# A change to a kernel

A Trainium2 kernel in raw Bass. Each change is traced through the code before it is run; then its result is given, and at the end why.

## The inputs

The reference program's inputs, by name, type and shape:

~~~text
L0_attn_x: float32 [16, 256, 128]
L0_attn_W_in: float32 [384, 128]
L0_attn_W_out: float32 [128, 128]
L0_ffn_W1: float32 [8, 128, 512]
L0_ffn_b1: float32 [8, 512]
L0_ffn_W2: float32 [8, 512, 128]
L0_ffn_b2: float32 [8, 128]
L0_ffn_Wr: float32 [128, 8]
L0_ffn_br: float32 [8]
L1_attn_norm_w: float32 [128]
L1_attn_in_w: float32 [256, 128]
L1_attn_in_b: float32 [256]
L1_attn_gate_w: float32 [256, 128]
L1_attn_gate_b: float32 [256]
L1_attn_b_w: float32 [256, 256]
L1_attn_b_b: float32 [256]
L1_attn_c_w: float32 [256, 256]
L1_attn_c_b: float32 [256]
L1_attn_d_w: float32 [256, 256]
L1_attn_d_b: float32 [256]
L1_attn_out_w: float32 [128, 256]
L1_attn_out_b: float32 [128]
L1_attn_a_log: float32 [256]
L1_ffn_Wq: float32 [128, 2560]
L1_ffn_Wkv: float32 [128, 5120]
L1_ffn_Ws: float32 [128, 40]
L1_ffn_Wd: float32 [128, 40]
L1_ffn_Wo: float32 [64, 640]
L2_attn_wq: float32 [128, 64]
L2_attn_wk: float32 [128, 64]
L2_attn_wv: float32 [128, 64]
L2_attn_fcq_w: float32 [64, 1024]
L2_attn_fcq_b: float32 [1024]
L2_attn_fck_w: float32 [64, 1024]
L2_attn_fck_b: float32 [1024]
L2_attn_fcv_w: float32 [64, 1024]
L2_attn_fcv_b: float32 [1024]
L2_attn_fco_w: float32 [1024, 128]
L2_attn_fco_b: float32 [128]
L2_ffn_Wg: float32 [128, 8]
L2_ffn_W1: float32 [8, 128, 256]
L2_ffn_b1: float32 [8, 256]
L2_ffn_W2: float32 [8, 256, 128]
L2_ffn_b2: float32 [8, 128]
L3_attn_Wq: float32 [128, 128]
L3_attn_Wk: float32 [128, 128]
L3_attn_Wv: float32 [128, 128]
L3_attn_Wb: float32 [4, 128]
L3_attn_conv_q: float32 [128, 4]
L3_attn_conv_k: float32 [128, 4]
L3_attn_conv_v: float32 [128, 4]
L3_attn_fir_s: float32 [4, 32, 3]
L3_attn_fir_m: float32 [4, 32, 15]
L3_attn_fir_l: float32 [4, 32, 63]
L3_attn_gate_w: float32 [4, 5, 128]
L3_attn_gate_b: float32 [4, 5]
L3_attn_log_temp: float32 [4, 1]
L3_attn_eps_param: float32 [4, 1]
L3_attn_norm_w: float32 [32]
L3_attn_Wo: float32 [128, 128]
L3_ffn_Wg: float32 [128, 8]
L3_ffn_W_in: float32 [8, 128, 512]
L3_ffn_W_out: float32 [8, 256, 128]
~~~

## The kernel

This version passes the check below. Parts that the changes do not touch are left out, as marked.

~~~python
import numpy as np
import concourse.bass as bass
from concourse import mybir
from contextlib import ExitStack
F32 = mybir.dt.float32
ALU = mybir.AluOpType
ACT = mybir.ActivationFunctionType
AX = mybir.AxisListType
P = 128
BATCH, SEQ = 16, 256
TOKENS = BATCH * SEQ
GW = 512
GROUPS = TOKENS // GW
BPG = GW // SEQ
TPG = GW // P
TILES = TOKENS // P
# ... lines 17 to 24 left out
class Engine:
    latest = 0.0
    def __init__(self, name, ctx, nc):
        self.name, self.ctx, self.nc = name, ctx, nc
        self.queue, self.seen = [], {}
        self.sem, self.count = None, 0
        self.clock = 0.0
    def phase(self, label):
        self.sem = self.ctx.enter_context(self.nc.semaphore(f"{self.name}_{label}"))
        self.count = 0
    def wait(self, after):
        self.clock = max(self.clock, due(after) + HOP)
# ... lines 37 to 41 left out
    def run(self, emit, after=(), signal=True, cost=100.0):
# ... lines 43 to 50 left out
        expected[(id(sem), self.count)] = self.clock
# ... lines 52 to 56 left out
def flat(after):
    if after is None:
        return []
    if isinstance(after, tuple) and len(after) == 2 and isinstance(after[1], int):
        return [after]
    return [t for a in after for t in flat(a)]
class Slot:
    def __init__(self, tensor, index):
        self.tensor, self.index, self.after = tensor, index, []
    def __getitem__(self, key):
        return self.tensor[key]
class Pool:
    def __init__(self, slots):
        self.free = list(slots)
        self.slots = len(self.free)
    def take(self):
        assert self.free, ("no buffer is free here", self.slots)
        best = min(range(len(self.free)), key=lambda n: due(self.free[n].after))
        return self.free.pop(best)
    def put(self, slot, readers):
        slot.after = flat(readers)
        self.free.append(slot)
class Lane:
    def __init__(self, pieces):
        self.pieces, self.current, self.ready = list(pieces), None, 0.0
    def may_step(self):
        return self.current is not None or (len(self.pieces) > 0 and self.pieces[0][0]())
    def step(self):
        if self.current is None:
            self.current = self.pieces.pop(0)[1]()
        Engine.latest = 0.0
        needs = next(self.current, "end")
        self.ready = due(needs) if needs not in (None, "end") else Engine.latest
        if needs == "end":
# ... lines 91 to 104 stand in the diff
        for lag, f in reversed(stages):
            if 0 <= n - lag < len(units):
                f(units[n - lag])
        yield [units[n + 1 - lag]["t"] for lag, _ in stages if 0 <= n + 1 - lag < len(units) and "t" in units[n + 1 - lag]]
class Kernel:
    def __init__(self, nc, ins, out):
        self.nc, self.ins, self.out = nc, ins, out
        self.ctx = ExitStack()
        self.V = Engine("vector", self.ctx, nc)
        self.A = Engine("scalar", self.ctx, nc)
        self.G = Engine("gpsimd", self.ctx, nc)
        self.T = Engine("tensor", self.ctx, nc)
        self.D = Engine("sync", self.ctx, nc)
        self.stores = []
        self.table = 0
    def sb(self, name, shape, dt=F32):
        return self.ctx.enter_context(self.nc.sbuf_tensor(name, shape, dt))
# ... lines 122 to 124 left out
    def load(self, name, pairs, after=()):
# ... lines 126 to 130 left out
    def mm(self, products, after=(), start=True, stop=True):
        self.T.wait(after)
# ... lines 133 to 139 left out
    def mms(self, products, after=()):
        self.T.wait(after)
# ... lines 142 to 147 left out
    def turn(self, pairs, after=()):
        self.T.wait(after)
# ... lines 150 to 155 left out
    def tt(self, out, a, b, op, after=(), on=None):
        return (on or self.V).run(lambda eng: eng.tensor_tensor(out, a, b, op), after,
                                  cost=(100 + 2.2 * width(out) if on is self.G else 70 + 1.05 * width(out)))
    def ts(self, out, a, s1, s2, op0, op1=None, after=(), on=None):
        if op1 is None:
            return (on or self.V).run(lambda eng: eng.tensor_scalar(out, a, s1, None, op0), after, cost=70 + 0.7 * width(out))
        return (on or self.V).run(lambda eng: eng.tensor_scalar(out, a, s1, s2, op0, op1), after, cost=70 + 0.7 * width(out))
    def recip(self, out, a, after=()):
        return self.V.run(lambda eng: eng.reciprocal(out, a), after, cost=70 + 6.3 * width(out))
    def stt(self, out, a, s, b, op0, op1, after=()):
        return self.V.run(lambda eng: eng.scalar_tensor_tensor(out=out, in0=a, scalar=s, in1=b, op0=op0, op1=op1), after, cost=70 + 1.05 * width(out))
    def red(self, out, a, op, after=(), negate=False):
        return self.V.run(lambda eng: eng.tensor_reduce(out, a, AX.X, op, negate=negate), after, cost=70 + 1.05 * width(a))
    def scan(self, out, decay, add, after=()):
# ... lines 170 to 180 left out
        return self.A.run(emit, after, cost=switch + 180 + (100 if accum is not None else 0) + 0.83 * width(out))
    def vcopy(self, out, a, after=(), on=None):
        return (on or self.V).run(lambda eng: eng.tensor_copy(out, a), after, cost=70 + 1.05 * width(out))
    def acopy(self, out, a, after=(), scale=1.0):
        return self.act(out, a, ACT.Copy, scale=scale, after=after)
    def fill(self, out, value, after=(), on=None):
        return (on or self.G).run(lambda eng: eng.memset(out, value), after)
    def keep_where(self, ap, pattern, base, mult, op, fill, after=()):
        return self.G.run(lambda eng: eng.affine_select(out=ap, in_=ap, compare_op=op, fill=fill, base=base,
                                                        pattern=pattern, channel_multiplier=mult), after)
    def setup(self):
        self.xT = self.sb("x_channels", [P, TOKENS])
        self.xn = self.sb("normed_channels", [P, TOKENS])
        self.ident = self.sb("identity", [P, P])
        self.mean_w = self.sb("mean_weights", [P, P])
        self.eps = self.sb("eps_columns", [P, 4])
        self.scratch = Pool([Slot(self.sb(f"scratch{i}", [P, GW]), i) for i in range(SCRATCH)])
        self.banks = Pool([Slot(self.ctx.enter_context(self.nc.psum_tensor(f"bank{i}", [P, GW], F32)), i)
                           for i in range(8)])
        self.gate_slots = Pool([Slot(self.sb(f"gate_tile{i}", [P, GW]), i) for i in range(GATE_SLOTS)])
        for slot in self.gate_slots.free:
            slot.sem, slot.landed = self.ctx.enter_context(self.nc.semaphore(f"gate_tile{slot.index}")), 0
        self.stats = Pool([Slot(self.sb(f"stats{i}", [P, 16]), i) for i in range(12)])
        self.phase("setup")
        t = [self.fill(self.ident[:, :], 0.0),
             self.fill(self.mean_w[:, :], 1.0 / P)]
        for i, e in enumerate((1e-5, 1e-6, 0.0, 1.0)):
            t.append(self.fill(self.eps[:, i:i + 1], e))
        a = self.keep_where(self.ident[:, :], [[-1, P]], 0, 1, ALU.not_equal, 1.0, after=t)
        self.const = [a, t]
        for e in (self.V, self.A, self.T):
            e.wait(self.const)
# ... lines 213 to 218 stand in the diff
        return t[:, g * GW:(g + 1) * GW]
    def layernorm(self, g):
        x, xn = self.cols(self.xT, g), self.cols(self.xn, g)
        mean, sq, var = self.banks.take(), self.scratch.take(), self.banks.take()
        t_mean = self.mm([(mean[:, :], self.mean_w[:, :], x)], after=[mean.after, self.x_ready[g]])
        yield
        t_d = self.tt(xn, x, mean[:, :], ALU.subtract, after=[t_mean, self.xn_read[g]])
        yield
        self.banks.put(mean, t_d)
        t_sq = self.act(sq[:, :], xn, ACT.Square, after=[t_d, sq.after])
        yield
        t_var = self.mm([(var[:, :], self.mean_w[:, :], sq[:, :])], after=[t_sq, var.after])
        yield
        t_r = self.inverse_root(sq[:, :], var, self.eps[:, 0:1], t_var)
        yield
# ... lines 234 to 248 stand in the diff
        t = self.red(col, v3(score), ALU.max, after=after)
# ... lines 250 to 256 left out
        return self.tt(v3(mask), v3(tmp), b(col), ALU.is_equal, after=t)
    def softmax_experts(self, name, Wr, after, bias=None):
        N = TILES * EXPERTS
        bank = self.banks.take()
        for g in range(GROUPS):
# ... lines 262 to 287 left out
    def gates_to_rows(self, gates, label, after):
        rows = self.nc.dram_tensor(f"gate_rows_{label}", (EXPERTS, TOKENS), F32).ap()
        sem = self.ctx.enter_context(self.nc.semaphore(f"gate_rows_{label}"))
        stored = (sem, 16 * GROUPS)
# ... lines 292 to 307 left out
        expected[(id(sem), stored[1])] = self.V.clock + 2500.0
# ... lines 309 to 318 left out
    def experts(self, g, rows, acc, nf, hidden, gated, W2, b2, after, ahead=4):
        x = self.cols(self.xn, g)
        units = [{"e": e, "f": f} for e in range(EXPERTS) for f in range(nf)]
        gates, used = {}, {e: [] for e in range(EXPERTS)}
        def fetch(u):
            if u["f"] == 0:
                gates[u["e"]] = self.gate_tile(*rows, u["e"], g)
        def up(u):
            u.update(hidden(u["e"], u["f"], x))
        def times_gate(u):
            e = u["e"]
            u["t"] = gated(u, gates[e])
            used[e].append(u["t"])
            if u["f"] == nf - 1:
                self.gate_slots.put(gates[e], used[e])
        def down(u):
            n = u["e"] * nf + u["f"]
            tok = self.mm([(acc[:, :], W2(u["e"], u["f"]), u["slot"][:, :])], after=[u["t"]] + ([acc.after] if n == 0 else []),
                          start=(n == 0), stop=(n == len(units) - 1 and b2 is None))
            self.scratch.put(u["slot"], tok)
            self.t_acc[g] = tok
        yield from staged(units, (0, fetch), (ahead, up), (ahead + 1, times_gate), (ahead + 4, down))
        if b2 is not None:
            gt = self.gate_slots.take()
            gt.landed += 16
            self.D.wait(gt.after)
            self.D.queue.append(lambda eng: eng.dma_start(gt[0:EXPERTS, :], rows[0][:, g * GW:(g + 1) * GW]).then_inc(gt.sem, 16))
            self.t_acc[g] = self.mm([(acc[:, :], b2, gt[0:EXPERTS, :])], after=[(gt.sem, gt.landed), after], start=False)
            self.gate_slots.put(gt, self.t_acc[g])
    def gate_and_add(self, g, acc, t_acc, s, silu=None):
        x = self.cols(self.xT, g)
        if silu is None:
            sl = self.scratch.take()
            t = self.act(sl[:, :], acc[:, :], ACT.Silu, after=[t_acc, sl.after])
            self.banks.put(acc, t)
        else:
            sl, t = silu, t_acc
        t = self.tt(sl[:, :], sl[:, :], s[:, :], ALU.mult, after=[t, s.token])
        self.scratch.put(s, t)
# ... lines 358 to 364 stand in the diff
            self.stores.append((sem, 16))
        else:
            yield
            yield from self.layernorm(g)
    def finish(self):
        self.D.wait(self.stores)
        with self.nc.Block() as block:
# ... lines 372 to 375 left out
            block.tensor(self.T.play)
        self.ctx.close()
LAYERS = [3]
# ... lines 379 to 384 stand in the diff
L0_FF = 4
def chebyshev_weights():
# ... lines 387 to 390 left out
    return beta / beta.sum()
def layer0(k, region):
    nc, ins = k.nc, k.ins
    beta = chebyshev_weights()
    assert [i for i in range(len(beta)) if beta[i] != 0] == list(L0_ORDERS)
    take = region.take
# ... lines 397 to 404 left out
    NO = len(L0_ORDERS)
    rows = NO * L0_HEADS
    head_sum = take("p (o r) -> p o r", o=NO, r=rows)
    head_back = take("p (n) -> p n", n=P)[0:rows, :]
    ones = take("p (n) -> p n", n=SEQ)
    gates = take("p (n) -> p n", n=TILES * EXPERTS)
    weight = take("p (n w) -> p n w", n=TILES, w=EXPERTS)
    small = k.load("L0_small", [(Wr, ins["L0_Wr"][:, :]), (br, ins["L0_br"][:, :].broadcast_to([P, EXPERTS])),
                                (Win, ins["L0_Win"][:, :]), (Wout, ins["L0_Wout"][:, :]), (b1, ins["L0_b1"][:, :]),
                                (b2, ins["L0_b2"][:, :])], after=region.free_after)
    big = k.load("L0_experts", [(W1[:, e, :], ins["L0_W1"][e, :, :]) for e in range(EXPERTS)] +
# ... lines 416 to 421 stand in the diff
        v = head_sum[:, o, o * L0_HEADS:(o + 1) * L0_HEADS]
        t1 = k.fill(v, 1.0, after=t)
        t2 = k.keep_where(v, [[-L0_DH, L0_HEADS]], 0, 1, ALU.is_ge, 0.0, after=t1)
        const.append(k.keep_where(v, [[L0_DH, L0_HEADS]], L0_DH - 1, -1, ALU.is_ge, 0.0, after=t2))
    hb = head_back.rearrange("p (h d) -> p h d", d=L0_DH)
    bank, buf = k.banks.take(), k.scratch.take()
    t0 = k.ts(buf[:, 0:rows], head_sum[:, 0, :], float(beta[L0_ORDERS[0]]), None, ALU.mult, after=[const, buf.after])
    for o in range(1, NO):
        t0 = k.stt(buf[:, 0:rows], head_sum[:, o, :], float(beta[L0_ORDERS[o]]), buf[:, 0:rows], ALU.mult, ALU.add, after=t0)
    t0 = k.turn([(bank[0:rows, 0:P], buf[:, 0:rows])], after=[bank.after, t0])
    t0 = k.vcopy(head_back, bank[0:rows, 0:P], after=t0)
    k.banks.put(bank, t0)
    k.scratch.put(buf, t0)
    for e in range(EXPERTS):
        const.append(k.fill(weight[:, :, e:e + 1], float(EXPERTS - e)))
# ... lines 437 to 443 stand in the diff
        tmp, col = k.scratch.take(), k.scratch.take()
        t = yield from k.one_hot_first(gates, lg[:, 0:W], tmp[:, 0:W], col[:, 0:TILES],
                                       weight.rearrange("p n w -> p (n w)"), TILES, EXPERTS,
                                       after=[t_p, tmp.after, col.after])
        yield
        t_gates = k.tt(gates, gates, pr[:, 0:W], ALU.mult, after=[t, t_p])
        for s in (lg, pr, tmp, col):
            k.scratch.put(s, t_gates)
        yield
        return (yield from k.gates_to_rows(gates, "L0", t_gates))
    def attention(g):
        x = k.cols(k.xn, g)
        k.T.wait(small)
# ... lines 457 to 470 left out
        t_v = k.acopy(v[:, :], b[:, :], after=[t, v.after])
# ... lines 472 to 518 left out
        t_c = [k.scan(kc[0:rows, j * SEQ:(j + 1) * SEQ], ones[0:rows, :], sums[1][0:rows, j * SEQ:(j + 1) * SEQ],
                      after=[t_sum[1], kc.after]) for j in range(BPG)]
        t = k.tt(kc[0:rows, :], kc[0:rows, :], sums[0][0:rows, :], ALU.mult, after=[t_c, t_sum[0]])
# ... lines 522 to 524 left out
        t = k.mm([(den[:, :], head_back, kc[0:rows, :])], after=[t, den.after])
        yield
        t = k.ts(kc[:, :], den[:, :], 1e-7, None, ALU.add, after=t)
# ... lines 528 to 533 left out
        t = k.mm([(b[:, :], Wout, num[:, :])], after=[t, b.after])
        yield
# ... lines 536 to 542 stand in the diff
        acc = k.banks.take()
        def hidden(e, f, x):
# ... lines 545 to 549 left out
            return {"slot": s, "t": t}
        def gated(u, gate):
# ... lines 552 to 561 stand in the diff
        gate_rows.append((yield from route()))
# ... lines 563 to 574 stand in the diff
        assert self.at + n <= self.words, ("region", self.at + n)
        ap = self.tensor[:, self.at:self.at + int(np.prod(list(sizes.values())))]
        self.at += n
        return ap if len(sizes) == 1 else ap.rearrange(pattern, **sizes)
# ... lines 579 to 581 left out
def top_mask(k, mask, score, tmp, pick, col, weight, n, w, count, after):
    t = after
    for r in range(count):
        t = yield from k.one_hot_first(pick, score, tmp, col, weight, n, w, after=t)
# ... lines 586 to 617 left out
def layer1(k, region):
    nc, ins = k.nc, k.ins
    take = region.take
    Iw = take("p (n) -> p n", n=256)
    Gw = take("p (n) -> p n", n=256)
    Bw, Cw, Dw = [take("p (c n) -> p c n", c=2, n=256) for _ in range(3)]
    Ow = take("p (c n) -> p c n", c=2, n=P)
    cols = take("p (n) -> p n", n=16)
    decay = take("p (c n) -> p c n", c=2, n=SEQ)
    one = take("p (n) -> p n", n=SEQ)
# ... lines 628 to 632 left out
    small = k.load("L1_small", [(Iw, ins["L1_Iw"][:, :]), (Gw, ins["L1_Gw"][:, :]), (cols, ins["L1_cols"][:, :])] +
                   [(w, ins[n][:, :].rearrange("(c p) n -> p c n", p=P))
                    for w, n in ((Bw, "L1_Bw"), (Cw, "L1_Cw"), (Dw, "L1_Dw"), (Ow, "L1_Ow"))], after=region.free_after)
    big = k.load("L1_ffn", [(Wsd, ins["L1_Wsd"][:, :])] +
                 [(Wx[n], ins[f"L1_W{n}"][:, :].rearrange("p (e n) -> p e n", e=L1_E)) for n in ("q", "k", "v")] +
                 [(Wo[:, 0:2, :], ins["L1_Wo"][0:2 * P, :].rearrange("(c p) n -> p c n", p=P)),
# ... lines 639 to 644 stand in the diff
    in_b, gate_b, b_b, c_b, d_b, a_log = [cols[:, 2 * i:2 * i + 2] for i in range(6)]
    out_b, norm_w = cols[:, 12:13], cols[:, 13:14]
# ... lines 647 to 653 stand in the diff
        t = k.act(sq[:, :], x, ACT.Square, after=[k.xn_ready[g], sq.after])
# ... lines 655 to 662 left out
        k.T.wait(small)
# ... lines 664 to 702 left out
        for s, _ in u:
# ... lines 704 to 707 left out
        for y, _ in ys:
# ... lines 709 to 715 stand in the diff
    heads = lambda a: a.rearrange("p (h d) -> p h d", d=L1_DH)
    routed, projected, outputs, gated_out, passed = {}, {}, {}, {}, []
# ... lines 718 to 720 left out
    def route(g):
        k.T.wait(big)
        x = k.cols(k.xn, g)
        bank, sg, mk, sc, tmp, pick, col = [k.banks.take()] + [k.scratch.take() for _ in range(6)]
        t = k.mms([(bank[:, i * W:(i + 1) * W], x[:, i * P:(i + 1) * P], Wsd) for i in range(TPG)],
                  after=[bank.after, k.xn_ready[g]])
        yield
        t_s = k.act(sg[:, 0:NW], bank[:, 0:NW], ACT.Sigmoid, after=[t, sg.after])
        k.banks.put(bank, t_s)
        yield
        t = k.vcopy(sc[:, 0:NW], sg[:, 0:NW], after=[t_s, sc.after, tmp.after, pick.after, col.after, mk.after])
        t = yield from top_mask(k, mk[:, 0:NW], sc[:, 0:NW], tmp[:, 0:NW], pick[:, 0:NW], col[:, 0:NR],
                                weight.rearrange("p n w -> p (n w)"), NR, L1_E, L1_K, after=t)
        t_g = k.tt(sg[:, 0:NW], sg[:, 0:NW], mk[:, 0:NW], ALU.mult, after=t)
        for s in (sc, tmp, pick, col):
            k.scratch.put(s, t_g)
        routed[g] = (sg, mk, t_g)
    def project(bt):
# ... lines 739 to 751 left out
        def add(u):
# ... lines 753 to 755 left out
            else:
                acc, t_acc = u["all"]["sum"]
# ... lines 758 to 762 left out
        def turn_sum(u):
# ... lines 764 to 766 left out
            acc, t = u["all"]["sum"]
# ... lines 768 to 784 left out
        projected[bt] = (turned, t_turned, vs)
# ... lines 786 to 826 left out
        outputs[bt] = out
        yield
    def combine(bt):
# ... lines 830 to 833 left out
        fo, fo_tokens = gated_out[g]
# ... lines 835 to 859 left out
        def copy(u):
            if u["e"] < L1_E - 1:
                return
            bank, at = u["tile"]["bank"], k.scratch.take()
            u["t"] = [k.acopy(at[:, 0:2 * P], bank[:, 0:2 * P], after=[u["t"], at.after]),
                      k.acopy(at[0:64, 2 * P:3 * P], bank[0:64, 2 * P:3 * P], after=u["t"])]
            k.banks.put(bank, u["t"])
            u["at"] = at
        def project_out(u):
            if u["e"] < L1_E - 1:
                return
            n, at, bank = u["tile"]["n"], u["at"], k.banks.take()
            t = k.mm([(bank[:, 0:P], Wo[0:w, c, :], at[0:w, c * P:(c + 1) * P]) for c, w in pieces],
                     after=[u["t"], bank.after])
            k.scratch.put(at, t)
            t = k.acopy(fo[:, n * P:(n + 1) * P], bank[:, 0:P], after=[t, fo.after])
# ... lines 876 to 878 left out
        yield from staged(units, (0, kept_heads), (1, over_heads), (2, turn), (3, copy), (4, project_out))
        if b == BPG - 1:
            routed.pop(g)
# ... lines 882 to 901 stand in the diff
                           ("in_b", "gate_b", "b_b", "c_b", "d_b", "a_log", "out_b", "norm_w")] +
# ... lines 903 to 906 left out
    return {"L1_Iw": T("L1_attn_in_w"), "L1_Gw": T("L1_attn_gate_w"), "L1_Bw": T("L1_attn_b_w"),
            "L1_Cw": T("L1_attn_c_w"), "L1_Dw": T("L1_attn_d_w"), "L1_Ow": T("L1_attn_out_w"), "L1_cols": cols,
# ... lines 909 to 936 left out
def layer2(k, region):
    nc, ins = k.nc, k.ins
    take = region.take
# ... lines 940 to 953 left out
    loaded = k.load("L2", [(Wg, ins["L2_Wg"][:, :]), (Wqk, ins["L2_Wqk"][:, :]), (Wv, ins["L2_Wv"][:, :]),
                           (cols, ins["L2_cols"][:, :]), (Fqk, ins["L2_Fqk"][:, :]), (Fv[0:L2_DH, :], ins["L2_Fv"][:, :]),
                           (Fv_b, ins["L2_Fv_b"][:, :].broadcast_to([P, L2_HEADS * L2_DH])),
                           (Fo, ins["L2_Fo"][:, :].rearrange("(c p) n -> p c n", p=P))], after=region.free_after)
    big = k.load("L2_experts", [(b1, ins["L2_b1"][:, :]), (b2, ins["L2_b2"][:, :]),
                                (W1, ins["L2_W1"].rearrange("e d f -> d e f"))] +
# ... lines 960 to 968 stand in the diff
    def route():
        lg, pr, t_p = yield from k.softmax_experts("L2", Wg, loaded)
        k.scratch.put(lg, t_p)
        spare = [k.scratch.take() for _ in range(5)]
        t_gates = yield from top2_gates(k, gates, pr, t_p, weight.rearrange("p n w -> p (n w)"), spare)
        for s in spare + [pr]:
            k.scratch.put(s, t_gates)
        yield
        return (yield from k.gates_to_rows(gates, "L2", t_gates))
    def attention(g):
# ... lines 979 to 997 left out
        acc = k.banks.take()
        pairs, state = {}, {}
        def query_key(u):
            m, b, half = u["m"], u["b"], u["half"]
# ... lines 1002 to 1024 left out
        def times_v(u):
            m, b, half = u["m"], u["b"], u["half"]
# ... lines 1027 to 1036 left out
            if b == BPG - 1 and half == 1:
# ... lines 1038 to 1040 left out
                for q, _ in pairs[m]["qk"]:
                    k.scratch.put(q, t)
        def fold(u):
            m = u["m"]
            if u["b"] == BPG - 1 and u["half"] == 1:
                state["t"] = k.mm([(acc[:, :], Fo[:, m, :], pairs[m]["s"][:, :])],
                                  after=[pairs[m]["t"]] + ([acc.after] if m == 0 else []),
                                  start=(m == 0), stop=(m == L2_PAIRS - 1))
                k.scratch.put(pairs[m]["s"], state["t"])
        units = [{"m": m, "b": b, "half": half} for m in range(L2_PAIRS) for b in range(BPG) for half in range(2)]
        yield from staged(units, (0, query_key), (1, exps), (2, normalise), (4, turn), (6, times_v), (8, fold))
        k.scratch.put(zqk, state["t"])
        for i in range(TPG):
            for s, _ in v[i]:
                k.scratch.put(s, state["t"])
# ... lines 1056 to 1062 stand in the diff
        acc = k.banks.take()
        def hidden(e, f, x):
# ... lines 1065 to 1069 left out
            return {"slot": s, "t": t}
        def gated(u, gate):
# ... lines 1072 to 1079 stand in the diff
            "L2_Fv_b": a["L2_attn_fcv_b"].reshape(1, -1), "L2_Fo": a["L2_attn_fco_w"],
            "L2_cols": np.concatenate([columns(a["L2_attn_" + n]) for n in ("fcq_b", "fck_b", "fco_b")], axis=1),
# ... lines 1082 to 1089 left out
L3_CHUNKS = SEQ // L3_CHUNK
# ... lines 1091 to 1094 left out
L3_PE_TAPS = 12
def l3_constants():
# ... lines 1097 to 1102 left out
    path = np.zeros((P, L3_PATHS, P), np.float32)
    for h in range(L3_H):
# ... lines 1105 to 1111 stand in the diff
    Wo = take("p (n) -> p n", n=P)
    Wb = take("p (n) -> p n", n=L3_H)
    taps = take("p (n) -> p n", n=3 * L3_CONV + sum(L3_FIRS) + 1)
# ... lines 1115 to 1128 left out
    NP = L3_H * L3_PATHS
    probs = take("p (n) -> p n", n=TILES * NP)
    loaded = k.load("L3", [(Wqkv, ins["L3_Wqkv"][:, :]), (Wo, ins["L3_Wo"][:, :]), (Wb, ins["L3_Wb"][:, :]),
                           (taps, ins["L3_taps"][:, :]), (GW_, ins["L3_gate_w"][:, :]), (consts, ins["L3_consts"][:, :]),
                           (row, ins["L3_row"][:, :].broadcast_to([P, L3_H * (L3_PATHS + 2)])), (Wg, ins["L3_Wg"][:, :])],
                    after=region.free_after)
    big = k.load("L3_experts", [(W1, ins["L3_W1"].rearrange("e d f -> d e f"))] +
# ... lines 1136 to 1143 stand in the diff
    const.append(k.ts(head_mean, head_block, 1.0 / L3_D, None, ALU.mult, after=[loaded, free]))
    const.append(k.vcopy(Wbx, Wb.unsqueeze(2).to_broadcast([P, L3_H, L3_D]), after=[loaded, free]))
    conv_w = [taps[:, i * L3_CONV:(i + 1) * L3_CONV] for i in range(3)]
# ... lines 1147 to 1161 stand in the diff
    t1 = k.act(inv_t, log_t, ACT.Exp, scale=-1.0, after=[loaded, rs.after])
    t = k.ts(eps, eps, 0.0, 0.2, ALU.max, ALU.min, after=loaded)
# ... lines 1164 to 1172 stand in the diff
            n = HT * NP
            t = k.mms([(bank[:, i * NP:(i + 1) * NP], k.xn[:, (half * HT + i) * P:(half * HT + i + 1) * P], GW_)
                       for i in range(HT)], after=[bank.after, k.xn_ready])
            yield
            pr = probs[:, half * n:(half + 1) * n]
            rows = pr.rearrange("p (n w) -> p n w", w=L3_PATHS)
# ... lines 1179 to 1181 left out
            t = k.tt(by_tile, bank[:, 0:n].rearrange("p (i n) -> p i n", i=HT), gate_b.unsqueeze(1).to_broadcast([P, HT, NP]),
                     ALU.add, after=[t, free])
            k.banks.put(bank, t)
            def per_head(v, op, t):
                toks = []
                for h in range(L3_H):
                    a = by_tile[:, :, h * L3_PATHS:(h + 1) * L3_PATHS]
                    toks.append(k.ts(a, a, v[:, h:h + 1], None, op, after=t))
# ... lines 1190 to 1211 left out
    def expert_gates():
# ... lines 1213 to 1222 left out
        for which, m in enumerate((m1, m2)):
# ... lines 1224 to 1276 left out
    prepared = {}
    def front(g):
        x = k.cols(k.xn, g)
        def project(u):
            u["b"] = k.banks.take()
            w = Wbx.rearrange("p h d -> p (h d)") if u["n"] == 3 else Wqkv[:, u["n"] * P:(u["n"] + 1) * P]
            u["t"] = k.mm([(u["b"][:, :], w, x)], after=[u["b"].after, k.xn_ready[g]])
# ... lines 1284 to 1301 left out
        def silu(u):
# ... lines 1303 to 1328 left out
        t_q, t_k, t_v, t = [u["t"] for u in units]
# ... lines 1330 to 1347 left out
        fronts[g] = (q, t_q), (kk, t_k), (kb, t_kb), nat
    def invert(g):
# ... lines 1350 to 1420 left out
        prepared[g] = dict(q=(q, t_q), k=(kk, [t_k, gram_read]), k_nat=(k_nat, t_kn), u=(u, t_u), w=(w, t_w))
# ... lines 1422 to 1429 left out
    def filters_of(g):
        v, t_v = values.pop(g)
# ... lines 1432 to 1435 left out
        def add_path(p, value, t_value):
# ... lines 1437 to 1441 left out
            used = t
# ... lines 1443 to 1447 left out
        def taken(n, j):
            at = VP - L3_FIRS[n] + 1 + j
            return v[:, :, at:at + SEQ], fir_w[n][:, j:j + 1]
        sums = {}
        def product(u):
            src, tap = taken(u["n"], u["j"])
            s = k.scratch.take()
            u["s"], u["t"] = s, k.act(batches(s[:, :]), src, ACT.Identity, scale=tap, after=[s.after, t_v])
        def add(u):
            if u["j"] == 0:
                sums[u["n"]] = (u["s"], u["t"])
            else:
                s, t = sums[u["n"]]
                t = k.tt(s[:, :], s[:, :], u["s"][:, :], ALU.add, after=[t, u["t"]], on=k.G)
# ... lines 1462 to 1464 left out
        add_path(4, v[:, :, VP:], t_v)
        next(short)
        yield
        n, K = 2, L3_FIRS[2]
        b, s = k.banks.take(), k.scratch.take()
# ... lines 1470 to 1476 stand in the diff
        for j in range(L3_PE_TAPS, K):
            src, tap = taken(n, j)
            t = k.stt(batches(s[:, :]), src, tap, prev, ALU.mult, ALU.add, after=[t, s.after, t_v])
            if j == L3_PE_TAPS:
                k.banks.put(b, t)
                prev = batches(s[:, :])
            if j % 3 == 2:
                next(short, None)
                yield
        for _ in short:
# ... lines 1487 to 1494 left out
        vpads.put(v, [t, [t_s for _, t_s in sums.values()]])
        k.scratch.put(pt, t)
        filtered[g] = (o, state["t"])
    values, fronts, filtered, deltas = {}, {}, {}, {}
    def recur(g):
        d = prepared.pop(g)
        (q, t_q), (kk, t_k), (k_nat, t_kn), (u, t_u), (w, t_w) = d["q"], d["k"], d["k_nat"], d["u"], d["w"]
        S = [k.scratch.take(), k.scratch.take()]
# ... lines 1503 to 1507 left out
        for c in range(L3_CHUNKS):
# ... lines 1509 to 1511 left out
            at = lambda b: (TPG // BPG * b + tl) * P + ci * L3_CHUNK
# ... lines 1513 to 1527 left out
            if c < L3_CHUNKS - 1:
# ... lines 1529 to 1535 left out
                k.T.wait(t_S)
# ... lines 1537 to 1568 left out
        deltas[g] = (dl, t_dl)
        yield
    def blend(g):
# ... lines 1572 to 1574 left out
        o, filtered_t = filtered.pop(g)
# ... lines 1576 to 1583 left out
        t = yield from unit_rows(o, t, k.eps[:, 0:1], head_mean, norm_w)
# ... lines 1585 to 1587 left out
        yield
# ... lines 1589 to 1595 stand in the diff
        acc = k.banks.take()
        def hidden(e, f, x):
# ... lines 1598 to 1603 left out
        def gated(u, gate):
            s, bg = u["slot"], u["bg"]
            t = k.tt(s[:, :], s[:, :], bg[:, :], ALU.mult, after=u["t"])
# ... lines 1607 to 1614 stand in the diff
            yield from part(g)
            into.append(g)
# ... lines 1617 to 1629 stand in the diff
            "L3_taps": np.concatenate([g("conv_q"), g("conv_k"), g("conv_v")] +
                                      [g("fir_" + n).reshape(P, -1) for n in "sml"] +
                                      [np.tile(g("norm_w"), L3_H).reshape(P, 1)], axis=1),
            "L3_gate_w": g("gate_w").reshape(L3_H * L3_PATHS, P).T,
            "L3_row": np.concatenate([g(n).reshape(1, -1) for n in ("gate_b", "log_temp", "eps_param")], axis=1),
            "L3_consts": l3_constants(), "L3_Wg": a["L3_ffn_Wg"], "L3_W1": a["L3_ffn_W_in"], "L3_W2": a["L3_ffn_W_out"]}
def columns(v):
    return v.reshape(-1, P).T
def layouts(a):
    d = {"x": a["L0_attn_x"].reshape(TOKENS, P).T}
    if 0 in LAYERS:
        d.update({
            "L0_W1": a["L0_ffn_W1"], "L0_W2": a["L0_ffn_W2"], "L0_b1": columns(a["L0_ffn_b1"]), "L0_b2": a["L0_ffn_b2"],
            "L0_Wr": a["L0_ffn_Wr"], "L0_br": a["L0_ffn_br"].reshape(1, EXPERTS),
            "L0_Win": a["L0_attn_W_in"].T, "L0_Wout": a["L0_attn_W_out"].T})
# ... lines 1645 to 1651 left out
def build(nc, ins, out, layers=LAYERS):
    k = Kernel(nc, ins, out)
    k.setup()
# ... lines 1655 to 1673 stand in the diff
    from concourse.bass_utils import run_bass_kernel_spmd
    arrays = {name: np.ascontiguousarray(a) for name, a in layouts({n: np.asarray(a) for n, a in inputs.items()}).items()}
    nc = bacc.Bacc("TRN2", target_bir_lowering=False, num_devices=1)
    ins = {name: nc.dram_tensor(f"in_{name}", a.shape, mybir.dt.from_np(a.dtype), kind="ExternalInput").ap()
# ... lines 1678 to 1681 left out
    return np.ascontiguousarray(r.results[0]["out_x"].T).reshape(BATCH, SEQ, P)
~~~

## The check

Each version is built for the chip and then run in the instruction-level simulator with its race detector on. The run must end, and the outputs must be finite and agree with the reference within bounds. A version can fail by a data race, a semaphore race, a deadlock, NaN or inf, wrong values, a read of memory that it has not written, or a refusal by the build. The simulator fills memory that was never written with NaN and refuses most reads of bytes that still belong to an earlier tile. The race detector takes semaphore waits and drains, with what follows from them, as order. Queue order serves between TensorE's matmuls and transposes, except in the row-tile case below; on another engine it does not order a compute instruction's write after an earlier compute instruction's read, whatever the distance. It also counts as data races, when nothing orders them, two engines on one PSUM bank and 32-partition quadrant, reads included; two matmuls from different row tiles of one tiling mode into one bank and quadrant; and two Pool instructions in which different Q7 cores both read or both write the same 16 partitions, the cores being counted from each operand's start partition. A wait on an engine's compute instruction covers its earlier compute instructions. Most reads of SBUF or PSUM bytes last written under another tensor's name are refused, padding included.

## Change 1, to the kernel above

~~~diff
--- before.py
+++ after.py
@@ -91,14 +91,13 @@
             self.current = None
     def over(self):
         return self.current is None and not self.pieces
-def run_lanes(k, *lanes):
-    while not all(lane.over() for lane in lanes):
-        able = [lane for lane in lanes if lane.may_step()]
-        able = [lane for lane in able if len(k.banks.free) > 3 or lane.current is not None] or able
-        assert able, "no lane may go on"
-        now = k.T.clock
-        ready = [lane for lane in able if lane.ready <= now]
-        (ready[0] if ready else min(able, key=lambda lane: lane.ready)).step()
+def step_lanes(k, lanes):
+    able = [lane for lane in lanes if lane.may_step()]
+    assert able, "no lane may go on"
+    room = len(k.banks.free) > 3 and len(k.scratch.free) > ROOM
+    able = [lane for lane in able if room or lane.current is not None] or able
+    ready = [lane for lane in able if lane.ready <= k.T.clock]
+    (ready[0] if ready else min(able, key=lambda lane: lane.ready)).step()
 def staged(units, *stages):
     last = max(lag for lag, _ in stages)
     for n in range(len(units) + last):
@@ -213,6 +212,7 @@
         self.x_ready = [self.load(f"x{g}", [(self.cols(self.xT, g), self.ins["x"][:, g * GW:(g + 1) * GW])])
                         for g in range(GROUPS)]
         self.xn_ready = [None] * GROUPS
+        self.normed = [0] * GROUPS
         self.t_acc = [None] * GROUPS
         self.xn_read = [[] for _ in range(GROUPS)]
     def cols(self, t, g):
@@ -234,15 +234,17 @@
         self.xn_ready[g] = self.tt(xn, xn, sq[:, :], ALU.mult, after=[t_r, t_d])
         self.scratch.put(sq, self.xn_ready[g])
         self.xn_read[g] = []
+        self.normed[g] += 1
         yield
     def inverse_root(self, out, bank, eps, after):
         t = self.act(out, bank[:, :], ACT.Ln, bias=eps, after=after)
         self.banks.put(bank, t)
         return self.act(out, out, ACT.Exp, scale=-0.5, after=t)
+    def normed_for(self, number):
+        return lambda g: self.normed[g] >= number
     def first_layernorm(self):
-        if self.first_layer:
-            for g in range(0, GROUPS, 4):
-                run_lanes(self, *[Lane([(lambda: True, lambda h=h: self.layernorm(h))]) for h in range(g, g + 4)])
+        half = GROUPS // 2
+        return [Lane([(lambda: True, lambda g=g: self.layernorm(g)) for g in range(m, GROUPS, half)]) for m in range(half)]
     def one_hot_first(self, mask, score, tmp, col, weight, n, w, after):
         v3 = lambda a: a.rearrange("p (n w) -> p n w", w=w)
         b = lambda c: c.unsqueeze(2).to_broadcast([P, n, w])
@@ -358,7 +360,7 @@
         self.x_ready[g] = self.tt(x, x, sl[:, :], ALU.add, after=t)
         self.scratch.put(sl, self.x_ready[g])
         self.xn_read[g] = [t_acc, s.token]
-        if self.last_layer:
+        if self.normed[g] == self.layers:
             self.D.wait(self.x_ready[g])
             sem = self.ctx.enter_context(self.nc.semaphore(f"store_group{g}"))
             self.D.queue.append(lambda eng: eng.dma_start(self.out[:, g * GW:(g + 1) * GW], x).then_inc(sem, 16))
@@ -379,6 +381,7 @@
 SCRATCH = 38
 REGION_WORDS = (10300, 12200)
 GATE_SLOTS = 4
+ROOM = 8
 L0_HEADS = 16
 L0_DH = P // L0_HEADS
 L0_ORDERS = (1, 2, 3, 4, 5)
@@ -416,6 +419,7 @@
                  [(W2[:, e, :, :], ins["L0_W2"][e, :, :].rearrange("(c p) d -> p c d", p=P)) for e in range(EXPERTS)])
     yield
     k.phase("L0")
+    mixed, normed = [None] * GROUPS, k.normed_for(k.started)
     t = [k.fill(head_sum, 0.0, after=region.free_after), k.fill(ones, 1.0)]
     const = [t[1]]
     for o in range(NO):
@@ -437,7 +441,6 @@
     const.append(t0)
     k.T.wait(const)
     k.V.wait(const)
-    k.first_layernorm()
     def route():
         W = TILES * EXPERTS
         lg, pr, t_p = yield from k.softmax_experts("L0", Wr, small, bias=br)
@@ -536,7 +539,7 @@
         s.token = k.acopy(s[:, :], b[:, :], after=[t, s.after])
         k.scratch.put(num, t)
         k.banks.put(b, s.token)
-        k.mixed[g] = s
+        mixed[g] = s
         yield
     def ffn(g, gate_rows):
         k.T.wait([big, small])
@@ -552,10 +555,9 @@
             s = u["slot"]
             return k.tt(s[:, :], s[:, :], gate[:, :], ALU.mult, after=[u["t"], gate.token])
         yield from k.experts(g, gate_rows, acc, L0_FF, hidden, gated, lambda e, f: W2[:, e, f, :], b2, after=small)
-        yield from k.gate_and_add(g, acc, k.t_acc[g], k.mixed[g])
-    run_layer(k, route, attention, ffn)
-def run_layer(k, route, mix, ffn):
-    k.mixed = [None] * GROUPS
+        yield from k.gate_and_add(g, acc, k.t_acc[g], mixed[g])
+    yield layer_lanes(route, attention, ffn, mixed, normed)
+def layer_lanes(route, mix, ffn, mixed, normed):
     gate_rows = []
     passed = []
     def routing():
@@ -563,12 +565,12 @@
     def experts(g):
         yield from ffn(g, gate_rows[0])
         passed.append(g)
-    run_lanes(k, Lane([(lambda: True, routing)]),
-              Lane([(lambda g=g: len(passed) >= g - 1, lambda g=g: mix(g)) for g in range(GROUPS)]),
-              Lane([(lambda g=g: k.mixed[g] is not None and gate_rows, lambda g=g: experts(g)) for g in range(GROUPS)]))
+    return [Lane([(lambda: all(normed(g) for g in range(GROUPS)), routing)]),
+            Lane([(lambda g=g: normed(g) and len(passed) >= g - 1, lambda g=g: mix(g)) for g in range(GROUPS)]),
+            Lane([(lambda g=g: mixed[g] is not None and gate_rows, lambda g=g: experts(g)) for g in range(GROUPS)])], passed
 class Region:
-    def __init__(self, tensor, words, free_after):
-        self.tensor, self.words, self.free_after, self.at = tensor, words, free_after, 0
+    def __init__(self, tensor, words, free_after, at=0):
+        self.tensor, self.words, self.free_after, self.at = tensor, words, free_after, at
     def take(self, pattern, **sizes):
         n = int(np.prod(list(sizes.values())))
         n += -n % 8
@@ -639,6 +641,7 @@
                   (Wo[0:64, 2, :], ins["L1_Wo"][2 * P:, :])])
     yield
     k.phase("L1")
+    mixed, normed = [None] * GROUPS, k.normed_for(k.started)
     const = [k.fill(one, 1.0, after=region.free_after)]
     for e in range(L1_E):
         const.append(k.fill(weight[:, :, e:e + 1], float(L1_E - e), after=region.free_after))
@@ -647,7 +650,6 @@
     t_a = k.act(a_log, a_log, ACT.Sigmoid, scale=-1.0, after=small)
     t_decay = [k.ts(decay[:, c, :], one, a_log[:, c:c + 1], None, ALU.mult, after=[t_a, const]) for c in range(2)]
     k.V.wait([const, t_decay, small])
-    k.first_layernorm()
     def recurrence(g):
         x = k.cols(k.xn, g)
         sq, b = k.scratch.take(), k.banks.take()
@@ -709,7 +711,7 @@
             k.scratch.put(y, t)
         s.token = k.stt(s[:, :], b[:, :], out_b, x, ALU.add, ALU.add, after=[t, s.after])
         k.banks.put(b, s.token)
-        k.mixed[g] = s
+        mixed[g] = s
         yield
     W = 2 * L1_H * L1_E
     NW = TPG * W
@@ -882,20 +884,18 @@
             for s in (sg, mk):
                 k.scratch.put(s, [t_g, [a["ts"] for a in tiles_out], t_out])
             t = k.act(fo[:, :], fo[:, :], ACT.Silu, after=fo_tokens)
-            yield from k.gate_and_add(g, None, t, k.mixed[g], silu=fo)
+            yield from k.gate_and_add(g, None, t, mixed[g], silu=fo)
             passed.append(g)
-    k.mixed = [None] * GROUPS
     attended = []
     def attend_and_count(bt):
         yield from attend(bt)
         attended.append(bt)
-    run_lanes(k, Lane([(lambda bt=bt: bt in outputs and k.mixed[bt // BPG] is not None, lambda bt=bt: combine(bt))
-                       for bt in range(BATCH)]),
-              Lane([(lambda g=g: len(passed) >= g - 1, lambda g=g: recurrence(g)) for g in range(GROUPS)]),
-              Lane([(lambda bt=bt: bt in projected, lambda bt=bt: attend_and_count(bt)) for bt in range(BATCH)]),
-              Lane([(lambda g=g: len(attended) >= BPG * (g - 1), lambda g=g: route(g)) for g in range(GROUPS)]),
-              Lane([(lambda bt=bt: bt // BPG in routed and len(attended) >= bt - 1, lambda bt=bt: project(bt))
-                    for bt in range(BATCH)]))
+    lane = lambda n, may_start, part: Lane([(lambda m=m: may_start(m), lambda m=m: part(m)) for m in range(n)])
+    yield [lane(BATCH, lambda bt: bt in outputs and mixed[bt // BPG] is not None, combine),
+           lane(GROUPS, lambda g: normed(g) and len(passed) >= g - 1, recurrence),
+           lane(BATCH, lambda bt: bt in projected, attend_and_count),
+           lane(GROUPS, lambda g: normed(g) and len(attended) >= BPG * (g - 1), route),
+           lane(BATCH, lambda bt: bt // BPG in routed and len(attended) >= bt - 1, project)], passed
 def layouts1(a):
     T = lambda n: a[n].T
     cols = np.concatenate([columns(a["L1_attn_" + n]) for n in
@@ -960,9 +960,9 @@
                  [(W2[:, e, :, :], ins["L2_W2"][e, :, :].rearrange("(c p) d -> p c d", p=P)) for e in range(EXPERTS)])
     yield
     k.phase("L2")
+    mixed, normed = [None] * GROUPS, k.normed_for(k.started)
     fq_b, fk_b, fo_b = cols[:, 0:8], cols[:, 8:16], cols[:, 16:17]
     const = [k.fill(weight[:, :, e:e + 1], float(EXPERTS - e), after=region.free_after) for e in range(EXPERTS)]
-    k.first_layernorm()
     k.V.wait([const, loaded])
     k.A.wait(loaded)
     k.T.wait(loaded)
@@ -1056,7 +1056,7 @@
         s = k.scratch.take()
         s.token = k.act(s[:, :], acc[:, :], ACT.Identity, bias=fo_b, after=[state["t"], s.after])
         k.banks.put(acc, s.token)
-        k.mixed[g] = s
+        mixed[g] = s
         yield
     def ffn(g, gate_rows):
         k.T.wait(big)
@@ -1072,8 +1072,8 @@
             s = u["slot"]
             return k.tt(s[:, :], s[:, :], gate[:, :], ALU.mult, after=[u["t"], gate.token])
         yield from k.experts(g, gate_rows, acc, L2_FF, hidden, gated, lambda e, f: W2[:, e, f, :], b2, after=big)
-        yield from k.gate_and_add(g, acc, k.t_acc[g], k.mixed[g])
-    run_layer(k, route, attention, ffn)
+        yield from k.gate_and_add(g, acc, k.t_acc[g], mixed[g])
+    yield layer_lanes(route, attention, ffn, mixed, normed)
 def layouts2(a):
     return {"L2_Wqk": np.concatenate([a["L2_attn_wq"], a["L2_attn_wk"]], axis=1), "L2_Wv": a["L2_attn_wv"],
             "L2_Fqk": np.concatenate([a["L2_attn_fcq_w"], a["L2_attn_fck_w"]], axis=0), "L2_Fv": a["L2_attn_fcv_w"],
@@ -1105,7 +1105,7 @@
         for p in range(L3_PATHS):
             path[h * L3_PATHS + p, p, h * L3_D:(h + 1) * L3_D] = 1.0
     return np.concatenate([np.concatenate(masks, axis=1).astype(np.float32), path.reshape(P, -1)], axis=1)
-def layer3(k, region, filters):
+def layer3(k, region, spare_words, other):
     nc, ins = k.nc, k.ins
     take = region.take
     Wqkv = take("p (n) -> p n", n=3 * P)
@@ -1136,8 +1136,7 @@
                  [(W2[:, e, :, :], ins["L3_W2"][e, :, :].rearrange("(c p) d -> p c d", p=P)) for e in range(EXPERTS)])
     yield
     k.phase("L3")
-    diag = filters.take("p (j n) -> p j n", j=L3_PE_TAPS, n=P)
-    filters.free_after = list(k.x_ready)
+    mixed, normed = [None] * GROUPS, k.normed_for(k.started)
     free = region.free_after
     const = [k.fill(weight[:, :, e:e + 1], float(EXPERTS - e), after=free) for e in range(EXPERTS)]
     const.append(k.fill(all_ones, 1.0, after=free))
@@ -1147,15 +1146,13 @@
     fir_at = [3 * L3_CONV + sum(L3_FIRS[:i]) for i in range(3)]
     fir_w = [taps[:, a:a + n] for a, n in zip(fir_at, L3_FIRS)]
     norm_w = taps[:, fir_at[2] + L3_FIRS[2]:fir_at[2] + L3_FIRS[2] + 1]
-    for j in range(L3_PE_TAPS):
-        const.append(k.ts(diag[:, j, :], k.ident[:, :], fir_w[2][:, j:j + 1], None, ALU.mult, after=[loaded, filters.free_after]))
     CP, VP = L3_CONV - 1, L3_LMAX - 1
-    pads = Pool([Slot(filters.take("p (b t) -> p b t", b=BPG, t=CP + SEQ), i) for i in range(4)])
-    vpads = Pool([Slot(filters.take("p (b t) -> p b t", b=BPG, t=VP + SEQ), i) for i in range(3)])
+    pads = Pool([Slot(spare_words.take("p (b t) -> p b t", b=BPG, t=CP + SEQ), i) for i in range(2)])
+    vpads = Pool([Slot(region.take("p (b t) -> p b t", b=BPG, t=VP + SEQ), i) for i in range(3)])
     for s in pads.free:
-        s.after = flat([k.fill(s[:, :, 0:CP], 0.0, after=filters.free_after), filters.free_after])
+        s.after = flat([k.fill(s[:, :, 0:CP], 0.0, after=free), free])
     for s in vpads.free:
-        s.after = flat([k.fill(s[:, :, 0:VP], 0.0, after=filters.free_after), filters.free_after])
+        s.after = flat([k.fill(s[:, :, 0:VP], 0.0, after=free), free])
     gate_b, log_t, eps = row[:, 0:NP], row[:, NP:NP + L3_H], row[:, NP + L3_H:NP + 2 * L3_H]
     rs = k.scratch.take()
     inv_t, keep = rs[:, 0:L3_H], rs[:, L3_H:2 * L3_H]
@@ -1164,9 +1161,13 @@
     t2 = k.ts(keep, eps, -5.0, 1.0, ALU.mult, ALU.add, after=[t, rs.after])
     k.V.wait([const, loaded, t1, t2])
     k.T.wait([const, loaded])
-    k.first_layernorm()
+    diag, t_diag = other.take("p (j n) -> p j n", j=L3_PE_TAPS, n=P), []
     done_before = {}
     def path_gates():
+        for j in range(L3_PE_TAPS):
+            t_diag.append(k.ts(diag[:, j, :], k.ident[:, :], fir_w[2][:, j:j + 1], None, ALU.mult,
+                               after=[loaded, list(k.x_ready)]))
+            yield
         HT = 16
         for half in range(TILES // HT):
             bank, cl = k.banks.take(), k.scratch.take()
@@ -1470,7 +1471,7 @@
         for j0 in range(0, L3_PE_TAPS, 3):
             j1 = min(L3_PE_TAPS, j0 + 3)
             t = k.mm([(b[:, :], diag[:, j, :], taken(n, j)[0]) for j in range(j0, j1)],
-                     after=[t_v, b.after], start=(j0 == 0), stop=(j1 == L3_PE_TAPS))
+                     after=[t_v, t_diag, b.after], start=(j0 == 0), stop=(j1 == L3_PE_TAPS))
             next(short)
             yield
         prev = batches(b[:, :])
@@ -1589,7 +1590,7 @@
         s.token = k.acopy(s[:, :], b[:, :], after=[t, s.after])
         k.scratch.put(o, t)
         k.banks.put(b, s.token)
-        k.mixed[g] = s
+        mixed[g] = s
         yield
     def ffn(g):
         k.T.wait(big)
@@ -1607,8 +1608,7 @@
             k.banks.put(bg, t)
             return k.tt(s[:, :], s[:, :], gate[:, :], ALU.mult, after=[t, gate.token], on=k.G)
         yield from k.experts(g, done_before["rows"], acc, L3_FF, hidden, gated, lambda e, f: W2[:, e, f, :], None, after=[])
-        yield from k.gate_and_add(g, acc, k.t_acc[g], k.mixed[g])
-    k.mixed = [None] * GROUPS
+        yield from k.gate_and_add(g, acc, k.t_acc[g], mixed[g])
     recurred, passed = [], []
     def counted(part, into):
         def run(g):
@@ -1617,13 +1617,14 @@
         return run
     def lane(may_start, part):
         return Lane([(lambda g=g: may_start(g), lambda g=g: part(g)) for g in range(GROUPS)])
-    run_lanes(k, Lane([(lambda: True, path_gates), (lambda: True, expert_gates)]),
-              lane(lambda g: g in deltas and g in filtered, blend),
-              lane(lambda g: g in prepared, counted(recur, recurred)),
-              lane(lambda g: g in fronts, invert),
-              lane(lambda g: len(recurred) >= g - 2 and len(passed) >= g - 3 and not fronts and len(vpads.free) > 0, front),
-              lane(lambda g: g in values and "probs" in done_before, filters_of),
-              lane(lambda g: k.mixed[g] is not None and "rows" in done_before, counted(ffn, passed)))
+    all_normed = lambda: all(normed(g) for g in range(GROUPS))
+    yield [Lane([(all_normed, path_gates), (all_normed, expert_gates)]),
+           lane(lambda g: g in deltas and g in filtered, blend),
+           lane(lambda g: g in prepared, counted(recur, recurred)),
+           lane(lambda g: g in fronts, invert),
+           lane(lambda g: normed(g) and len(recurred) >= g - 2 and len(passed) >= g - 3 and not fronts and len(vpads.free) > 0, front),
+           lane(lambda g: g in values and "probs" in done_before, filters_of),
+           lane(lambda g: mixed[g] is not None and "rows" in done_before, counted(ffn, passed))], passed
 def layouts3(a):
     g = lambda n: a["L3_attn_" + n]
     return {"L3_Wqkv": np.concatenate([g("Wq").T, g("Wk").T, g("Wv").T], axis=1), "L3_Wo": g("Wo").T, "L3_Wb": g("Wb").T,
@@ -1655,19 +1656,33 @@
     words = REGION_WORDS
     regions = [k.sb("weights_even", [P, words[0]]), k.sb("weights_odd", [P, words[1]])]
     free_after = []
+    used = [0, 0]
     def queue_loads(n):
-        own, other = [Region(regions[m], words[m], free_after) for m in (n % 2, 1 - n % 2)]
-        steps = layer3(k, own, other) if n == 3 else (layer0, layer1, layer2)[n](k, own)
+        m = n % 2
+        own = Region(regions[m], words[m], free_after)
+        if n == 3:
+            spare_words, other = [Region(regions[0], words[0], free_after, at) for at in (max(used[0], L3_PE_TAPS * P), 0)]
+            steps = layer3(k, own, spare_words, other)
+        else:
+            steps = (layer0, layer1, layer2)[n](k, own)
         next(steps)
+        used[m] = own.at
         return steps
+    k.layers = len(layers)
     queued = [queue_loads(n) for n in layers[:2]]
-    for i, n in enumerate(layers):
-        k.first_layer, k.last_layer = n == layers[0], n == layers[-1]
-        for _ in queued[i]:
-            pass
-        free_after = list(k.x_ready)
-        if i + 2 < len(layers):
-            queued.append(queue_loads(layers[i + 2]))
+    lanes, passed, k.started = [k.first_layernorm()], [[0] * GROUPS], 0
+    while k.started < len(layers) or not all(lane.over() for lane in sum(lanes, [])):
+        if k.started < len(queued) and len(passed[-1]) >= GROUPS - 1:
+            k.started += 1
+            own, through = next(queued[k.started - 1])
+            lanes.append(own)
+            passed.append(through)
+            continue
+        over = sum(all(lane.over() for lane in own) for own in lanes[1:])
+        if len(queued) < min(over + 2, len(layers)):
+            free_after = list(k.x_ready)
+            queued.append(queue_loads(layers[len(queued)]))
+        step_lanes(k, [lane for own in lanes for lane in own if not lane.over()])
     k.finish()
 def kernel(**inputs):
     import concourse.bacc as bacc
~~~

### Trace

1. Hunks in order.
 - `run_lanes` becomes `step_lanes`: one step per call, and starting a lane now also needs `len(k.scratch.free) > ROOM`.
 - `setup` gains `normed`, `layernorm` counts it, and `normed_for` tests it.
 - `first_layernorm` returns lanes instead of running them.
 - `gate_and_add` chooses the store by `normed[g] == layers`.
 - `ROOM = 8`.
 - Layers 0 to 2: `mixed` becomes local, lanes are yielded, starts are gated on `normed`.
 - `Region` takes a start `at`.
 - Layer 3: `diag` moves to `other` and is written in `path_gates`; `pads` go from 4 slots to 2 in `spare_words`; `vpads` move to the layer's own region; the FIR matmul waits on `t_diag`.
 - `build`: a single loop over all lanes.

2. Which layers run? `LAYERS = [3]`, so `layers[:2]` is `[3]` and `k.layers = 1`. `queue_loads(3)` has m = 1. `own` is the odd region with 12200 words. `used[0]` is 0, so `at` is max(0, 12·128) = 1536 for `spare_words` and 0 for `other`. The hunks for layers 0 to 2 emit nothing here.

3. Control flow of the loop. `passed` starts as `[[0] * GROUPS]`, with GROUPS = 4096/512 = 8. On the first trip `started` 0 < 1 and 8 >= 7, so `started` becomes 1 and `next(queued[0])` resumes layer 3 past its load yield. There `k.normed_for(k.started)` captures 1. `yield [...], passed` yields a pair, which `own, through` unpacks. Afterwards `len(queued)` = 1 is not below min(over + 2, 1) = 1, so nothing more is queued. The loop ends when all lanes are over, then `finish` runs.

4. Does each first layernorm happen once? half = 4; lane m takes groups m and m + 4, so 0,4 / 1,5 / 2,6 / 3,7. Each raises `normed[g]` from 0 to 1. In the expert phase `self.normed[g] == self.layers` is 1 == 1, so the store branch is taken for all 8 groups and no second layernorm is emitted. `finish` still waits on `self.stores`.

5. Can a reader of `xn` now be emitted before its layernorm, with a token of None? `front(g)` has `normed(g)` in its start test, and `self.normed[g] += 1` follows the assignment of `xn_ready[g]`. Its matmul carries `k.xn_ready[g]`. `path_gates` reads all groups with `k.xn_ready`, and its piece starts under `all_normed`. `expert_gates` is the next piece of that lane. The expert lane needs `"rows" in done_before`. Every printed consumer is emitted behind its producer.

6. `diag`. Writers: 12 vector `ts` into words 0..1535 of the even region, reading `k.ident` and `fir_w`. Vector waited `self.const` in `setup`, and `loaded` is in `after`. Reader: tensor matmuls in `filters_of`. Those start only with `"probs" in done_before`, presumably recorded by `path_gates` at its end in a left-out line. If the list were short at that moment, would the wait be too small? The 12 `ts` are all appended before the first gate matmul, so the list is full whenever any probabilities exist. `after=[t_v, t_diag, b.after]` flattens to real tokens. The old wait through `const` is replaced by this one.

7. Do `diag` and `pads` overlap? `diag` ends at word 1536 and `spare_words` begins at 1536. Two pads of 2·(CP + 256) words are far below the remaining 8764. With one layer the even region has no earlier tenant, and `free_after` is `[]`, which is right because nothing was there. The pad heads are filled by `k.fill(..., 0.0)` and their tokens go into `s.after`.

8. Are two `pads` enough? The stages that take and return them are in left-out lines. Front lanes run one group at a time, and `staged` runs later stages first, so an older unit can return its pad before a newer one takes it. Two slots hold if a pad lives two ticks or less. Reuse order comes from `slot.after`. A short pool would meet the assert in `take`, at build; the printed lines do not show that.

9. `vpads` in the own region: 3·2·(VP + 256) words, taken after the layer's weights. These bytes overlap no load, since `at` only advances. The total against 12200 cannot be formed, because the takes and sizes of layer 3 are left out. The assert `self.at + n <= self.words` would be a build refusal. `used[m] = own.at` is recorded before these takes, which matters to no later layer here.

10. Banks. A layernorm takes `mean` and `var` at once. From 8 free, if no bank has come back: first start leaves 6, second 4, and 4 > 3 lets a third leave 2; then no new lane starts while one is running, until more than 3 banks are free again. `mean` returns after `t_d`, `var` in `inverse_root`. The new mixture is layernorms beside `front`, `invert` and `recur`. Could a running front meet an empty pool? Its bank life is partly left out. Starts still need more than 3 free, now with more than 8 scratch tiles too, so admission is stricter than before. The risk is a build assert, unproved.

11. Could the bank reuse race? `t_mean` carries `mean.after`, `t_var` carries `var.after`, and the square carries `sq.after`. `put` records `t_d` and the Ln token as readers. The Trainium skill's PSUM page makes two engines on one bank and quadrant a collision; each bank here passes between engines only by a waited token.

12. Could emission order make a hang? Waits are on tokens of instructions already emitted, so engine queues follow a topological order. Could `able` be empty? Layernorm lanes are always startable; after them `path_gates` is, and it opens `filters_of` and then the expert gates. Fronts 0, 1 and 2 fill the three `vpads`, and `filters_of` frees them once probabilities exist. `passed >= g - 3` then advances with the experts. No printed cycle remains.

13. Old names: `k.mixed`, `k.first_layer`, `k.last_layer`, `filters` and `run_lanes` are replaced in every printed use.

14. Weighing. No certain fault was found. The remaining risks are build asserts: odd-region words with `vpads`, two pads, and pool exhaustion in the new mixture. The riskiest new access is the `diag` read by the FIR matmuls, closed by `after=[t_v, t_diag, b.after]` with `t_diag` complete. The forecast is a pass, with a refusal by the build as the main alternative.

Verdict before the run: it passes the check (chance of passing: 70 in 100).

### Result

The version passed the check.

## Why change 1 passed

A near version failed with a data race:

~~~text
RaceCondition: Single-core race (core 0)
WRITE(weights_even) without proper synchronization with prior op READ(weights_even) which is DVE instruction #31, but this WRITE is only synchronized with DVE instructions through #30.
[cut]
~~~

From that version to this one:

~~~diff
--- before.py
+++ after.py
@@ -1662,5 +1662,5 @@
         own = Region(regions[m], words[m], free_after)
         if n == 3:
-            spare_words, other = [Region(regions[0], words[0], free_after, at) for at in (used[0], 0)]
+            spare_words, other = [Region(regions[0], words[0], free_after, at) for at in (max(used[0], L3_PE_TAPS * P), 0)]
             steps = layer3(k, own, spare_words, other)
         else:
~~~

The place most easily broken is the even region, which layer 3 now cuts twice: `spare_words` for `pads`, and `other` for `diag`. With `LAYERS = [3]` no even layer is queued, so `used[0]` stays 0. The line `for at in (max(used[0], L3_PE_TAPS * P), 0)` puts `pads` at word max(0, 12·128) = 1536, exactly where `diag` ends.

The near version had `(used[0], 0)`, so both cuts began at word 0 and `pads` lay on `diag`. Its message names `weights_even` and a WRITE ordered only through DVE instruction #30, while #31 still reads. The pair is not fully named. Likely #31 reads a pad in a front, and the write is a `diag` `ts`, whose `after=[loaded, list(k.x_ready)]` names no pad reader. Of the layernorms a front needs only `normed(g)`, whereas `path_gates` needs `all_normed`, so a front can be emitted first.

The rule comes from the message and the check: outside TensorE a compute instruction's write needs a wait or an explicit drain covering an earlier compute instruction's read of the same bytes, and queue order does not give it. Each cut orders only its own accesses, so only disjoint words keep them safe. The later `diag` reads are closed by `after=[t_v, t_diag, b.after]`.

On a chip. No chip run of this version is shown, and a pass in the simulator leaves that open.

The trace in hindsight. The forecast was right. Step 7 decided it: it put the end of `diag` and the start of `spare_words` both at word 1536, and 10300 − 1536 = 8764 recounts correctly. Step 2 gave the needed `used[0]` of 0. 

Steps 8, 9 and 10 rested on left-out lines: the life of a pad, the word total of the odd region, and the banks held by a front. Step 6 presumed where the probabilities are recorded. The pass settles these doubts for this build: two pads, the odd region and the pools sufficed. Step 7 did not ask what would happen without the `max`; the near run shows it.

To carry over. When one buffer is cut by two allocators with separate start offsets, compute both ranges for the configuration that actually runs, including a recorded use of zero. Tokens kept by each cut do not order accesses across an overlap.
